# A change to a kernel

A Trainium2 kernel in raw Bass. Each change is traced through the code before it is run; then its result is given, and at the end why.

## The inputs

From the reference program:

~~~python
kernel_name = 'mk_hybrid_d1_jaxref_r4_37da21'
~~~

The reference program's inputs, by name, type and shape:

~~~text
L0_attn_a_x: float32 [2, 2048, 256]
L0_attn_a_Wqkv: float32 [256, 192]
L0_attn_a_Wout: float32 [64, 256]
L0_attn_a_bout: float32 [256]
L0_attn_b_Wq: float32 [256, 256]
L0_attn_b_bq: float32 [256]
L0_attn_b_Wk: float32 [256, 256]
L0_attn_b_bk: float32 [256]
L0_attn_b_Wv: float32 [256, 256]
L0_attn_b_bv: float32 [256]
L0_attn_b_Wo: float32 [256, 256]
L0_attn_b_bo: float32 [256]
L0_ffn_ln_gamma: float32 [256]
L0_ffn_ln_beta: float32 [256]
L0_ffn_abel_w: float32 [256, 256]
L0_ffn_abel_b: float32 [256]
L0_ffn_moe_gate_w: float32 [256, 8]
L0_ffn_moe_gate_b: float32 [8]
L0_ffn_ew1: float32 [8, 256, 512]
L0_ffn_eb1: float32 [8, 512]
L0_ffn_ew2: float32 [8, 512, 256]
L0_ffn_eb2: float32 [8, 256]
L0_ffn_gens: float32 [3, 256, 256]
L0_ffn_gc_w: float32 [512, 1]
L0_ffn_gc_b: float32 [1]
~~~

## The kernel

This version passes the check below. Parts that the changes do not touch are left out, as marked.

~~~python
from contextlib import ExitStack
import concourse.bass as bass
from concourse import mybir
F32, F32R, BF16, I32 = mybir.dt.float32, mybir.dt.float32r, mybir.dt.bfloat16, mybir.dt.int32
ACT, ALU, AX = mybir.ActivationFunctionType, mybir.AluOpType, mybir.AxisListType
P = 128
EPS = 1e-5
BANK = 512
LOWEST = -3.0e38
def build(nc, d, out):
    B, N, C = d["L0_attn_a_x"].shape
    HD = d["L0_attn_a_Wout"].shape[0]
    E, _, H = d["L0_ffn_ew1"].shape
    NROT = d["L0_ffn_gens"].shape[0]
    HEADS = 8
    DH = HD // HEADS
    T = B * N
    NT = T // P
    BT = N // P
    KC = C // P
    HC = H // P
    GT = BANK // P
    NG = NT // GT
    SLOTS = 2 * T // P + E - 1
    REGION = T + P
    CW = C + 2
# ... lines 27 to 32 stand in the diff
            return ctx.enter_context(nc.sbuf_tensor(name, shape, dt))
        taken = []
        def sem(name):
            taken.append(nc.alloc_semaphore(name))
            return taken[-1]
        def release(first):
            nc.clear_and_free_semaphores(taken[first:])
            del taken[first:]
            nc.all_engine_barrier()
        def under(name, shape, dt):
            with nc.sbuf_tensor(name, shape, dt) as t:
                return t
        low1_in = under("low1_in", [P, E, KC, H], F32)
        xs = sb("xs", [P, NT, C])
        keys = under("keys", [P, 2, KC, N], F32)
        rows = under("rows", [P, 2, 2, (KC + HC) * P], F32)
        xh = sb("xh", [P, NT, CW])
        values = under("values", [P, 2, BT, C], F32)
        low2_in = under("low2_in", [P, E, HC, C], F32)
        ab = sb("ab", [P, NT, C])
        ew1 = sb("ew1", [P, KC, E, H])
        queries = under("queries", [P, 2, KC, N], F32)
        ew2 = sb("ew2", [P, HC, E, C])
# ... lines 56 to 61 left out
        vbp = sb("vbp", [2 * QROW + 1, C], BF16)
        sel = sb("sel", [2 * QROW + E, E, P], BF16)
        wa = sb("wa", [P, KC, C])
        wvo = sb("wvo", [P, KC, C])
        qbias = sb("qbias", [P, KC])
        gam = sb("gam", [P, KC])
        ident = sb("ident", [P, P])
        identb = sb("identb", [P, P], BF16)
        causal = sb("causal", [P, P], BF16)
        tri = sb("tri", [P, P], BF16)
        onesb = sb("onesb", [P, P], BF16)
        onesf = sb("onesf", [1, P])
        mhalf = sb("mhalf", [P, 2 * GT])
        eidx = sb("eidx", [P, E])
        ebase = sb("ebase", [P, E])
        steps = sb("steps", [P, NT])
        sidx = sb("sidx", [P, SLOTS])
        zero = sb("zero", [P, CW])
        token = sb("token", [P, NT])
        ctxm = sb("ctxm", [HD + 1, B, C])
        wout = sb("wout", [HD, C])
        hmask = sb("hmask", [HD, HD])
        shares = under("shares", [P, 2, 2, BANK], F32)
# ... lines 85 to 91 stand in the diff
        xs_out = nc.dram_tensor("residual", (NG, P, GT * C), F32).ap()
        ab_out = nc.dram_tensor("dense", (NG, P, GT * C), F32).ap()
        x_in = sem("x_in")
        class Arena:
            def __init__(self, flat):
                self.flat, self.at = flat, 0
            def take(self, *shape, dt=F32, rows=P):
                n = 1
                for s in shape:
                    n *= s
                w = n if dt in (F32, I32) else (n + 1) // 2
                v = self.flat[0:rows, self.at:self.at + w]
                self.at += w
                assert self.at <= self.flat.shape[1], self.at
                if dt != F32:
                    v = v.bitcast(dt)
                if len(shape) == 2:
                    v = v.rearrange("p (a b) -> p a b", a=shape[0])
                if len(shape) == 3:
                    v = v.rearrange("p (a b c) -> p a b c", a=shape[0], b=shape[1])
                return v
        def flat(t):
            return t[:].rearrange("p a b -> p (a b)")
        wqkv = flat(ab)[:, NT * C - KC * 3 * HD:].rearrange("p (c n) -> p c n", c=KC)
        R = flat(xh)[:, 0:KC * C].rearrange("p (c j) -> p c j", c=KC)
# ... lines 117 to 126 left out
        def weights():
            a = Arena(flat(xh))
# ... lines 129 to 159 left out
            ti, ri, zi = a2.take(NT, dt=I32), a2.take(NT, dt=I32), a2.take(1, dt=I32)
            ji = a2.take(SLOTS, dt=I32)
            w_small, w_ew, w_gens, w_proj = sem("w_small"), sem("w_ew"), sem("w_gens"), sem("w_proj")
            zero_ok, zeroed = sem("zero_ok"), sem("blank_tile")
            consts, iotas, order = sem("consts"), sem("iotas"), sem("pool_order")
            drift_ok, ew1_ps, ew1_ok, abw_ps, rows_ok = sem("drift"), sem("ew1_ps"), sem("ew1_centred"), sem("abw_ps"), sem("bias_rows")
# ... lines 166 to 180 left out
            with nc.Block() as block:
                @block.sync
                def _(sp):
# ... lines 184 to 194 left out
                    assert len(small) == 11
# ... lines 196 to 211 left out
                        sp.dma_start(o, d[f"L0_attn_b_W{k}"].rearrange("(c p) n -> p c n", p=P)).then_inc(w_proj, 16)
                    for c in range(KC):
                        sp.dma_start(ew1[:, c, :, :], d["L0_ffn_ew1"][:, c * P:(c + 1) * P, :].rearrange("e p h -> p e h")
                                     ).then_inc(w_ew, 16)
                    for c in range(HC):
                        sp.dma_start(ew2[:, c, :, :], d["L0_ffn_ew2"][:, c * P:(c + 1) * P, :].rearrange("e p h -> p e h")
                                     ).then_inc(w_ew, 16)
                    sp.wait_ge(zero_ok, 2)
                    sp.dma_start(xg[E * REGION:E * REGION + P, :], zero[:]).then_inc(zeroed, 16)
                    sp.wait_ge(zeroed, 16)
                @block.gpsimd
                def _(pool):
                    n = 0
                    def then(ins):
                        nonlocal n
                        n += 1
                        ins.then_inc(order, 1)
                        pool.wait_ge(order, n)
                    def select(t, pattern, base, cm, op, fill):
                        return pool.affine_select(out=t, in_=t, compare_op=op, fill=fill, base=base, pattern=pattern,
                                                  channel_multiplier=cm)
                    pool.iota(ki, pattern=[[1, 24]], base=127, channel_multiplier=0).then_inc(iotas, 1)
                    pool.iota(ei, pattern=[[1, E]], base=-E, channel_multiplier=0).then_inc(iotas, 1)
# ... lines 235 to 241 stand in the diff
                    pool.memset(onesf[:], 1.0).then_inc(consts, 1)
                    then(pool.memset(eye, 0.0))
                    select(eye, [[P, KC], [-1, C]], 0, 1, ALU.not_equal, 1.0).then_inc(consts, 1)
# ... lines 245 to 251 stand in the diff
                    select(causal[:], [[-1, P]], 0, 1, ALU.is_ge, LOWEST).then_inc(consts, 1)
                    then(pool.memset(sel[:], 0.0))
                    for q in range(3):
                        then(select(sel[:], [[-1, E], [0, P]], -QROW * q, 1, ALU.not_equal, 1.0))
                    hm = hmask[:].rearrange("p (h e) -> p h e", h=HEADS)
                    then(pool.memset(hmask[:], 1.0))
                    then(select(hm, [[-DH, HEADS], [0, DH]], 0, 1, ALU.is_ge, 0.0))
                    then(select(hm, [[DH, HEADS], [0, DH]], DH - 1, -1, ALU.is_ge, 0.0))
                    pool.memset(onesb[:], 1.0).then_inc(consts, 1)
                    pool.memset(mhalf[:], -0.5).then_inc(consts, 1)
                    for t in (eb1p, eb2p, abbp, vbp):
                        pool.memset(t[:], 0.0).then_inc(consts, 1)
                @block.vector
                def _(v):
                    n = 0
                    def then(ins):
                        nonlocal n
                        n += 1
                        ins.then_inc(dve, 1)
                        v.wait_ge(dve, n)
                    def parts(o, src, width, rows):
                        r, q = rem[0:rows, 0:width], p2[0:rows, 0:width]
                        then(v.tensor_copy(o[0:rows, :], src))
                        then(v.tensor_tensor(r, src, o[0:rows, :], ALU.subtract))
                        then(v.tensor_copy(q, r))
                        then(v.tensor_copy(o[QROW:QROW + rows, :], q))
                        then(v.tensor_tensor(r, r, q, ALU.subtract))
                        return v.tensor_copy(o[2 * QROW:2 * QROW + rows, :], r)
                    v.wait_ge(iotas, 7)
# ... lines 281 to 284 left out
                    v.tensor_copy(token[:], ri)
# ... lines 286 to 318 left out
                    then(v.tensor_tensor(drift, bet, gam[:], ALU.subtract))
# ... lines 320 to 326 left out
                    parts(abbp, frow, C + E, 1).then_inc(rows_ok, 1)
                    v.wait_ge(zero_ok, 1)
                    v.tensor_copy(zero[:, C:C + 1], zi).then_inc(zero_ok, 1)
# ... lines 330 to 391 left out
                def _(pe):
# ... lines 393 to 447 left out
                    pe.wait_ge(rows_ok, 1)
# ... lines 449 to 480 left out
        def after(eng, semaphore, value):
            if not isinstance(value, int) or value >= 1:
                eng.wait_ge(semaphore, value)
        class Norm:
# ... lines 485 to 494 left out
            def statistics(self, v, n, tiles):
                u = n % self.ring
                st, dif, m2, var = self.st[n % 2], self.dif, self.m2, self.var
                for t in range(GT):
                    v.bn_stats(st[:, t, :], tiles[:, t, :]).then_inc(self.stats_ok, 1)
                v.wait_ge(self.stats_ok, GT * (n + 1))
                v.tensor_tensor(self.sum[u], st[:, :, 1], st[:, :, 4], ALU.add).then_inc(self.sums_ok, 1)
                v.tensor_tensor(dif, st[:, :, 1], st[:, :, 4], ALU.subtract).then_inc(self.sums_ok, 1)
# ... lines 503 to 515 left out
        qT = work[0:HD + 1, 0:T]
# ... lines 517 to 521 left out
        either = route.take(2 * SLOTS)
        texp, trow = (either[:, q * SLOTS:(q + 1) * SLOTS].bitcast(I32) for q in range(2))
        texpf = route.take(SLOTS)
        tails = route.take(E, dt=I32)
        def context():
# ... lines 527 to 540 left out
            fa = Arena(flat(xh)[:, KC * C:])
# ... lines 542 to 553 left out
            assert 2 * E == 2 * NG
            with nc.Block() as block:
# ... lines 556 to 573 left out
                def _(pool):
                    pool.memset(work[HD:HD + 1, 0:T], 1.0).then_inc(ones_ok, 1)
# ... lines 576 to 579 left out
                def _(v):
                    def rest_first(e):
                        v.wait_ge(high1_ok, KC * (e + 1))
                        after(v, st1[e % 2], 16 * (e // 2))
                        for c in range(KC):
                            v.tensor_tensor(rest1[e % 2][:, c], ew1[:, c, e, :], high1[e % 2][:, c], ALU.subtract).then_inc(rest1_ok, 1)
                    def rest_second(n):
# ... lines 587 to 589 left out
                        v.tensor_tensor(rest2[n % 4], bank[:, FY[n % 2], :].rearrange("p (h c) -> p h c", h=HH), ew2[:, hs, e, :],
                                        ALU.subtract).then_inc(rest2_ok, 1)
# ... lines 592 to 604 left out
                    for g in range(NG + 1):
# ... lines 606 to 609 left out
                        if g >= 1:
# ... lines 611 to 618 left out
                            v.tensor_tensor(k4, kps, cols(kmax.rearrange("p (t h) -> p t h", t=GT), DH), ALU.subtract
# ... lines 620 to 632 left out
                def _(act):
                    def turn(n):
# ... lines 635 to 644 left out
                    for g in range(NG + 1):
                        if g < NG:
# ... lines 647 to 650 left out
                            turn(2 * g)
# ... lines 652 to 663 left out
                        if g < NG:
                            folded(2 * g)
                            turn(2 * g + 1)
# ... lines 667 to 673 left out
                def _(pe):
                    def turn(n):
# ... lines 676 to 690 left out
                    for g in range(NG + 2):
                        if g < NG:
# ... lines 693 to 700 left out
                            turn(2 * g)
# ... lines 702 to 714 left out
                        if g < NG:
                            fold(2 * g)
                            turn(2 * g + 1)
# ... lines 718 to 732 left out
        def mixture(r):
            a = Arena(work[:, T:WORK - ROUTE])
# ... lines 735 to 738 left out
            m1, m2, i1 = (a.take(GT) for _ in range(3))
            posf = a.take(2, GT)
            i2 = posf[:, 0]
            mine = a.take(2, GT, E)
            eq, cand = mine[:, 0], mine[:, 1]
            cnt = [a.take(GT, E, dt=BF16) for _ in range(2)]
            run = [a.take(E, dt=BF16) for _ in range(2)]
            lg = [a.take(GT, E) for _ in range(2)]
            rt = Arena(work[:, 0:T])
            prod = rt.take(C, dt=BF16)
            ones, total = rt.take(NT), rt.take(E)
            done = rt.take(E, dt=I32)
            ntile, tincl, ends = rt.take(E), rt.take(E), rt.take(E)
            cmpn, cmpt, weight = rt.take(E, NT), rt.take(SLOTS, E - 1), rt.take(SLOTS, E - 1)
            tf, row, used = rt.take(SLOTS), rt.take(SLOTS), rt.take(SLOTS)
            z, gate, shut = ([rt.take(GT) for _ in range(2)] for _ in range(3))
            zz, gw2 = ([rt.take(GT, 2) for _ in range(2)] for _ in range(2))
            RING = 4
            x = Arena(flat(xh))
            x.take(2 * 2 * (KC + HC) * P)
            xr = [x.take(CW) for _ in range(RING)]
            xrT = [rows[:, u, :, 0:KC * P] for u in range(2)]
            hid = [x.take(H) for _ in range(2)]
            hidT = [rows[:, u, :, KC * P:] for u in range(2)]
# ... lines 763 to 768 stand in the diff
            if r == 0:
                att_ps, x1_ok = s("att_ps"), s("x1")
            nb_ok, xh_ok, res_ok = s("nb"), s("xh"), s("res")
            xT_ps, xT_ok, ab_ps, gelu_ok, lg_ok = s("xT_ps"), s("xT"), s("dense_ps"), s("gelu"), s("logits")
            dve, cnt_ok, rank_ps, pos_ok, slot_ok, rows_ok = (s("order"), s("cnt"), s("rank_ps"), s("pos"), s("slot"), s("rows"))
            run_ok, d_ok, ed_ok, tot_ps = s("run"), s("d"), s("ed"), s("tot_ps")
            zab_ok = s("zab")
# ... lines 776 to 782 stand in the diff
            spilled = [s(f"spilled{k}") for k in range(4)]
            BACK = 32 * NG // 4
            hidT_ps, hhigh_ok, hidT_ok, dn_ps, y_ok = s("hidT_ps"), s("hhigh"), s("hidT"), s("down_ps"), s("y")
            y_ld = [s(f"results_loaded{k}") for k in range(RING)]
            z_ok, ez_ok, gate_ok, y2_ok, xab_ok, y1_ok, x2_ok, o_st = (
                s("z"), s("ez"), s("gate"), s("y2"), s("xab"), s("y1"), s("x2"), s("stored"))
            sab_ok = s("shut_dense")
            FIRST = 2 * RING - 1
            TURNS = (SLOTS - 1 - FIRST) // RING
            HALF = GT // 2
            assert GT == 4
            TAIL = FIRST + TURNS * RING
            ranks = bank[:, 7, 0:GT * E].rearrange("p (t e) -> p t e", t=GT)
            logits = bank[:, 6, 0:GT * E].rearrange("p (t e) -> p t e", t=GT)
            tiles = lambda g: slice(g * GT, (g + 1) * GT)
            def over_tiles(eng, step=None, run=None):
                run = run or (lambda tiles: [step(*t) for t in tiles])
                run([(j, j % RING, j // RING) for j in range(FIRST)])
                with eng.Fori(0, TURNS) as i:
                    run([(i * RING + k, k % RING, i + k // RING) for k in range(FIRST, FIRST + RING)])
                run([(j, j % RING, j // RING) for j in range(TAIL, SLOTS)])
            def is_last(j):
                return isinstance(j, int) and j == SLOTS - 1
            with nc.Block() as block:
                @block.vector
                def _(v):
# ... lines 809 to 814 left out
                    def statistics(g):
# ... lines 816 to 820 left out
                            v.wait_ge(x1_ok, 2 * (g + 1))
                        nrm.statistics(v, g, xs[:, tiles(g), :])
                    def normalise(g):
                        u, q = g % 2, g % nrm.ring
                        v.wait_ge(nrm.root_ok, g + 1 if g < 4 else 3 + g // 2)
                        after(v, res_ok, GT * (g - 1))
                        for k in range(2):
                            v.scalar_tensor_tensor(nb[u][:, k, :], nrm.sum[q], -0.5, nrm.root[q][:, k, :], ALU.mult, ALU.mult
                                                   ).then_inc(nb_ok, 1)
                        v.tensor_scalar(c1[u], nrm.root[q][:, 0, :], 1.0, None, ALU.add).then_inc(nb_ok, 1)
                        v.wait_ge(nb_ok, 3 * (g + 1))
                        for t in range(GT):
                            v.tensor_scalar(xh[:, g * GT + t, 0:C], xs[:, g * GT + t, :], nrm.root[q][:, 1, t:t + 1],
                                            nb[u][:, 1, t:t + 1], ALU.mult, ALU.add).then_inc(xh_ok, 1)
                    eb = eidx[:].unsqueeze(1).to_broadcast([P, GT, E])
                    def best(src, m, i, onehot):
                        then(v.tensor_reduce(m, src, AX.X, ALU.max))
                        then(v.tensor_tensor(eq, src, cols(m, E), ALU.is_ge))
                        then(v.tensor_tensor(cand, eq, eb, ALU.mult))
                        then(v.tensor_reduce(i, cand, AX.X, ALU.min))
                        then(v.tensor_tensor(onehot, eb, cols(i, E), ALU.is_equal))
                    def choose(g):
                        found = lg[g % 2]
# ... lines 844 to 850 stand in the diff
                        v.tensor_tensor(cnt[g % 2], oh1, oh2, ALU.add).then_inc(cnt_ok, 1)
                        v.tensor_tensor(dtop[:, tiles(g)], m2, m1, ALU.subtract).then_inc(d_ok, 1)
                        v.wait_ge(cnt_ok, g + 1)
                        csum = found[:, 0]
                        then(v.tensor_reduce(csum, cnt[g % 2].rearrange("p t e -> p e t"), AX.X, ALU.add))
                        v.tensor_tensor(run[(g + 1) % 2], run[g % 2], csum, ALU.add).then_inc(run_ok, 1)
                        v.wait_ge(run_ok, g + 1)
                    def locate(g):
                        v.wait_ge(rank_ps, g + 1)
                        pos = lg[g % 2]
                        v.tensor_tensor(pos, ranks,
                                        ebase[:].unsqueeze(1).to_broadcast([P, GT, E]), ALU.add).then_inc(pos_ok, 1)
                        v.wait_ge(pos_ok, g + 1)
                        then(v.tensor_tensor(mine, oh[:, :, tiles(g), :], pos.unsqueeze(1).to_broadcast([P, 2, GT, E]), ALU.mult))
                        then(v.tensor_reduce(posf, mine, AX.X, ALU.add))
                        v.tensor_copy(slot[:, :, tiles(g)], posf).then_inc(slot_ok, 1)
                    def dense_gate(g):
                        v.wait_ge(gelu_ok, g + 1)
                        for t in range(g * GT, (g + 1) * GT):
                            after(v, zab_ok, t)
                            v.scalar_tensor_tensor(prod, ab[:, t, :], 1.0, gcw[:, 1, :], ALU.mult, ALU.mult,
                                                   accum_out=zab[:, t:t + 1]).then_inc(zab_ok, 1)
                    LATE = {NG // 2: (0,), NG // 2 + 1: (1,), NG // 2 + 2: (2, 3)}
                    assert NG == 8
# ... lines 875 to 901 left out
                    sx = cols(sidx[:], E - 1)
                    then(v.tensor_tensor(cmpt, sx, tincl[:, 0:E - 1].unsqueeze(1).to_broadcast([P, SLOTS, E - 1]), ALU.is_ge))
                    then(v.tensor_reduce(texpf, cmpt, AX.X, ALU.add))
                    v.tensor_copy(texp, texpf).then_inc(texp_ok, 1)
                    then(v.tensor_tensor(weight, cmpt, ntile[:, 0:E - 1].unsqueeze(1).to_broadcast([P, SLOTS, E - 1]), ALU.mult))
                    then(v.tensor_reduce(row, weight, AX.X, ALU.add))
                    then(v.tensor_tensor(row, sidx[:], row, ALU.subtract))
                    then(v.tensor_scalar(tf, texpf, float(REGION), float(-E * REGION), ALU.mult, ALU.add))
                    then(v.scalar_tensor_tensor(row, row, float(P), tf, ALU.mult, ALU.add))
                    then(v.tensor_scalar(used, sidx[:], tincl[:, E - 1:E], None, ALU.is_lt))
                    then(v.tensor_tensor(row, row, used, ALU.mult))
                    then(v.tensor_scalar(row, row, float(E * REGION), None, ALU.add))
                    v.tensor_copy(trow, row).then_inc(texp_ok, 1)
                    v.tensor_scalar(done, tincl, 1.0, None, ALU.max).then_inc(texp_ok, 1)
                    v.wait_ge(ed_ok, 1)
                    then(v.tensor_scalar(wts[:, :, 0], dtop, 1.0, None, ALU.add))
                    then(v.reciprocal(wts[:, :, 0], wts[:, :, 0]))
                    then(v.tensor_tensor(wts[:, :, 1], dtop, wts[:, :, 0], ALU.mult))
                    for g in range(NG // 2, NG):
                        dense_gate(g)
                    v.wait_ge(zab_ok, NT)
                    def copy_x(j, k, turn):
                        v.wait_ge(xhigh_ok, j + 1)
# ... lines 925 to 935 stand in the diff
                        after(v, zy_ok, j)
                        y = yr[k % RING]
                        v.scalar_tensor_tensor(junk, y[:, 0:C], 1.0, gcw[:, 0, :], ALU.mult, ALU.mult,
                                               accum_out=y[:, C:C + 1]).then_inc(zy_ok, 1)
                    def step(j, k, turn):
                        if not is_last(j):
                            copy_x(j + 1, k + 1, turn)
                        v.wait_ge(hhigh_ok, j + 1)
                        after(v, dn_ps, j - 1)
                        q = hidT[k % 2]
                        v.tensor_tensor(f32r(q[:, 1]), bank[:, 4 + k % 2, :], q[:, 0], ALU.subtract).then_inc(hidT_ok, 1)
# ... lines 947 to 955 stand in the diff
                        nonlocal n
                        n += 1
                        ins.then_inc(dve, 1)
                    def results(g, t):
                        if 0 <= g < NG:
                            q, i = res[g % RING], g * GT + t
                            v.wait_ge(y2_ok, i + 1)
                            v.scalar_tensor_tensor(q[:, t, 0, 0:C], q[:, t, 0, 0:C], gw2[g % 2][:, t, 0:1], q[:, t, 1, 0:C],
                                                   ALU.mult, ALU.add).then_inc(y1_ok, 1)
                    def dense_part(g, h):
                        if g >= 0:
                            v.wait_ge(sab_ok, GT * g + HALF * (h + 1))
                            i = slice(g * GT + h * HALF, g * GT + (h + 1) * HALF)
                            v.tensor_tensor(xs[:, i, :], xs[:, i, :], ab[:, i, :], ALU.add).then_inc(xab_ok, 1)
                    def whole(g, h):
                        if g >= 0:
                            v.wait_ge(xab_ok, 2 * g + h + 1)
                            v.wait_ge(y1_ok, GT * g + HALF * (h + 1))
                            i = slice(g * GT + h * HALF, g * GT + (h + 1) * HALF)
                            o = xs[:, i, :]
                            v.tensor_tensor(o, o, res[g % RING][:, h * HALF:(h + 1) * HALF, 0, 0:C], ALU.add).then_inc(x2_ok, 1)
                    for g in range(NG + 2):
                        u = g % 2
                        if g < NG:
                            v.wait_ge(y_ld[g % RING], 16 * (g // RING + 1))
                            v.wait_ge(spilled[g % 4], BACK + 32 * (g // 4 + 1))
                            then(v.tensor_tensor(zz[u], res[g % RING][:, :, :, C], wts[:, tiles(g), :], ALU.mult))
                            small(v.tensor_reduce(z[u], zz[u], AX.X, ALU.add))
                            dense_part(g - 2, 0)
                            results(g - 1, 0)
                            v.wait_ge(dve, n)
                            small(v.scalar_tensor_tensor(z[u], z[u], gcb[:], zab[:, tiles(g)], ALU.add, ALU.add))
                            dense_part(g - 2, 1)
                            results(g - 1, 1)
                            v.wait_ge(dve, n)
                            v.tensor_scalar(z[u], z[u], -87.0, None, ALU.max).then_inc(z_ok, 1)
                            results(g - 1, 2)
                            results(g - 1, 3)
# ... lines 994 to 1001 left out
                            v.tensor_tensor(gw2[u], wts[:, tiles(g), :], cols(gate[u], 2), ALU.mult).then_inc(gate_ok, 1)
                            v.tensor_tensor(shut[u], z[u], gate[u], ALU.mult).then_inc(gate_ok, 1)
                            v.wait_ge(gate_ok, 2 * (g + 1))
                        else:
                            for h in range(2):
                                dense_part(g - 2, h)
                            for t in range(GT):
                                results(g - 1, t)
# ... lines 1010 to 1012 left out
                def _(pool):
                    for g in range(4):
                        nrm.roots(pool, g)
                    for h in range(NG):
                        if h % 2 == 1 and h + 3 < NG:
                            nrm.roots(pool, h + 3, 2)
                        pool.wait_ge(rows_ok, 2 * (h + 1))
                        pool.wait_ge(slot_ok, h + 1)
                        for t in range(h * GT, (h + 1) * GT):
                            for k in range(2):
                                pool.indirect_dma_start(out=xg, out_offset=bass.IndirectOffsetOnAxis(ap=slot[:, k, t:t + 1], axis=0),
                                                        in_=xh[:, t, :], in_offset=None).then_inc(scat, 16)
                    pool.wait_ge(texp_ok, 2)
                    pool.wait_ge(padded, 16 * E)
                    pool.wait_ge(scat, 16 * 2 * NT)
                    def fetch(j):
                        at = pool.value_load(trow[0:1, j:j + 1], min_val=0, max_val=E * REGION)
                        pool.dma_start(xr[j % RING], xg[bass.ds(at, P), :]).then_inc(x_ld[j % RING], 16)
                    for j in range(RING):
                        fetch(j)
                    for j in range(SLOTS):
                        if j + RING < SLOTS:
                            pool.wait_ge(back_ok, j + 1)
# ... lines 1036 to 1044 stand in the diff
                        sp.wait_ge(res_ok, GT * (g + 1))
                        sp.dma_start(xs_out[g], xs[:, tiles(g), :].rearrange("p t c -> p (t c)")).then_inc(spilled[g % 4], 16)
                        sp.wait_ge(gelu_ok, g + 1)
                        sp.dma_start(ab_out[g], ab[:, tiles(g), :].rearrange("p t c -> p (t c)")).then_inc(spilled[g % 4], 16)
                    def fetch_weights(e):
                        after(sp, low_ld, WEIGHTS * e)
                        sp.wait_ge(spilled[e % 4], 32 * (e // 4 + 1))
                        sp.wait_ge(zab_ok, GT * (e + 1))
                        sp.dma_start(low1_in[:, e].rearrange("p c h -> p (c h)"), low1[e]).then_inc(low_ld, 16)
                        sp.dma_start(low2_in[:, e].rearrange("p h c -> p (h c)"), low2[e]).then_inc(low_ld, 16)
                        if r == 1:
                            sp.dma_start(ew2[:, :, e, :], high2[e].rearrange("p (h c) -> p h c", h=HC)).then_inc(low_ld, 16)
                    assert E == NG
                    EARLY = 2
                    for g in range(NG):
                        spill(g)
                        if 0 <= g - 3 < EARLY:
                            fetch_weights(g - 3)
                    sp.wait_ge(tails_ok, 1)
                    for e in range(E):
                        at = sp.value_load(tails[0:1, e:e + 1], min_val=e * REGION, max_val=e * REGION + T)
                        sp.dma_start(xg[bass.ds(at, P), :], zero[:]).then_inc(padded, 16)
                    sp.wait_ge(x_ld[RING - 1], 16)
                    for e in range(EARLY, E):
                        fetch_weights(e)
                    sp.wait_ge(texp_ok, 3)
                    for g in range(NG):
                        if g < E - 1:
                            sp.wait_ge(dn_ps, sp.value_load(done[0:1, g:g + 1], min_val=1, max_val=SLOTS))
                        else:
                            sp.wait_ge(dn_ps, SLOTS)
# ... lines 1076 to 1082 stand in the diff
                        sp.dma_start(res[g % RING].rearrange("p t k c -> p t (k c)"), y[:, tiles(g), :]).then_inc(y_ld[g % RING], 16)
                    if r == 1:
                        o = out.rearrange("b (n p) c -> p (b n) c", p=P)
                        for g in range(NG):
                            sp.wait_ge(x2_ok, 2 * (g + 1))
                            sp.dma_start(o[:, tiles(g), :], xs[:, tiles(g), :]).then_inc(o_st, 16)
                        sp.wait_ge(o_st, 16 * NG)
                @block.scalar
                def _(act):
                    for g in range(NG + 1):
                        if g < NG:
                            act.wait_ge(xT_ps, g + 1)
                            after(act, ab_ps, g - 1)
                            raised(act, xT[g % 2].rearrange("p c n -> p (c n)"), psum(2, 2)).then_inc(xT_ok, 1)
                            act.wait_ge(xh_ok, GT * (g + 1))
                            for t in range(GT):
                                act.activation(xs[:, g * GT + t, :], xs[:, g * GT + t, :], ACT.Identity, scale=c1[g % 2][:, t:t + 1],
                                               bias=nb[g % 2][:, 0, t:t + 1]).then_inc(res_ok, 1)
                            act.wait_ge(lg_ps, g + 1)
                            after(act, slot_ok, g - 1)
                            copy(act, lg[g % 2], logits).then_inc(lg_ok, 1)
                        if g >= 1:
                            act.wait_ge(ab_ps, g)
                            act.activation(ab[:, tiles(g - 1), :].rearrange("p t c -> p (t c)"), psum(4, 2), ACT.Gelu
                                           ).then_inc(gelu_ok, 1)
                    act.wait_ge(d_ok, NG)
# ... lines 1109 to 1115 stand in the diff
                        after(act, up_ps, j - 1)
                        raised(act, f32r(xrT[k % 2][:, 0]), bank[:, k % 2, 0:C]).then_inc(xhigh_ok, 1)
                    def step(j, k, turn):
                        act.wait_ge(up_ps, j + 1)
                        after(act, hidT_ps, j - 1)
                        act.activation(hid[k % 2], bank[:, 2 + k % 2, :], ACT.Gelu).then_inc(hid_ok, 1)
                        if not is_last(j):
                            high_x(j + 1, k + 1)
                        act.wait_ge(hidT_ps, j + 1)
                        after(act, dn_ps, j - 1)
                        copy(act, f32r(hidT[k % 2][:, 0]), bank[:, 4 + k % 2, :]).then_inc(hhigh_ok, 1)
                        if not isinstance(j, int) or j >= 1:
                            copy_y(j - 1, (k - 1) % RING, turn if k >= 1 else turn - 1)
                    high_x(0, 0)
                    over_tiles(act, step)
                    copy_y(SLOTS - 1, (SLOTS - 1) % RING, (SLOTS - 1) // RING)
                    for g in range(NG + 1):
                        h = g - 1
                        if g >= 1:
                            act.wait_ge(gate_ok, 2 * (h + 1))
                            for t in range(GT):
                                copy(act, res[h % RING][:, t, 1, 0:C], res[h % RING][:, t, 1, 0:C], gw2[h % 2][:, t, 1:2]).then_inc(y2_ok, 1)
                        if g < NG:
# ... lines 1139 to 1145 left out
                def _(pe):
# ... lines 1147 to 1153 left out
                    def turn(g):
                        pe.wait_ge(xh_ok, GT * (g + 1))
                        after(pe, xT_ok, g)
                        for c in range(KC):
                            for t in range(GT):
                                last = pe.transpose(bank[:, 2 + c, t * P:(t + 1) * P], xh[:, g * GT + t, c * P:(c + 1) * P], ident[:])
# ... lines 1160 to 1192 left out
                    for g in range(NG + 1):
                        if g < NG:
                            turn(g)
# ... lines 1196 to 1221 left out
                    def turn_x(j, k, turn):
                        pe.wait_ge(x_ld[k % RING], turn * 16 + 16)
                        after(pe, xrT_ok, j - 1)
                        for c in range(KC):
                            last = pe.transpose(bank[:, k % 2, c * P:(c + 1) * P], xr[k % RING][:, c * P:(c + 1) * P], ident[:])
# ... lines 1227 to 1252 left out
                    def run_tiles(run):
# ... lines 1254 to 1257 left out
                        for j, k, turn in run:
                            behind = before is not None
                            ahead = up(j, k, e, [] if is_last(j) else [j + 1])
                            if not is_last(j):
                                turn_x(j + 1, k + 1, turn + (k + 1) // RING)
# ... lines 1263 to 1273 left out
                    last_expert = expert(SLOTS - 1)
                    down_first(SLOTS - 1, SLOTS - 1, last_expert)
                    down_second(SLOTS - 1, SLOTS - 1, last_expert)
        def attention():
# ... lines 1278 to 1282 left out
            assert pw.at <= 2 * N
# ... lines 1284 to 1296 left out
            assert KC * C == BANK
# ... lines 1298 to 1305 left out
            with nc.Block() as block:
# ... lines 1307 to 1311 left out
                def _(v):
# ... lines 1313 to 1322 left out
                    def low_keys(g):
                        m = slice(g % GB * BANK, (g % GB + 1) * BANK)
                        v.wait_ge(khigh_ok, g + 1)
                        v.tensor_tensor(f32r(keys[:, 1, :, m]), bank[:, 0:2, :], keys[:, 0, :, m], ALU.subtract).then_inc(klow_ok, 1)
                    def low_queries_values(g):
# ... lines 1328 to 1330 left out
                        for c in range(KC):
                            v.scalar_tensor_tensor(f32r(queries[:, 1, c, m]), bank[:, 2 + c, :], qbias[:, c:c + 1], queries[:, 0, c, m],
                                                   ALU.add, ALU.subtract).then_inc(q_ok, 1)
                        v.wait_ge(vhigh_ok, g + 1)
                        ts = slice(l * GT, (l + 1) * GT)
                        v.tensor_tensor(f32r(values[:, 1, ts, :].rearrange("p t c -> p (t c)")), psum(4, 2),
                                        values[:, 0, ts, :].rearrange("p t c -> p (t c)"), ALU.subtract).then_inc(v_ok, 1)
                    def low_shares(n, some):
                        b, i = n // BT, n % BT
                        for c in range(i // GT + 1)[some]:
# ... lines 1341 to 1343 left out
                            v.tensor_tensor(f32r(shares[:, k % 2, 1, 0:wd]), bank[:, 4 + k % 2, 0:wd], shares[:, k % 2, 0, 0:wd],
                                            ALU.subtract).then_inc(pT_ok, 1)
                    for b in range(B):
# ... lines 1347 to 1349 left out
                        for q in (WA, WVO):
                            v.wait_ge(whigh_ok, 2 * b + q + 1)
                            v.tensor_tensor(f32r(shares[:, q, 1, :]), flat(weights_in[q]), shares[:, q, 0, :], ALU.subtract).then_inc(wlow_ok, 1)
# ... lines 1353 to 1408 left out
                def _(pe):
# ... lines 1410 to 1430 left out
                    def turn(b, i, c):
# ... lines 1432 to 1447 left out
                    for b in range(B):
# ... lines 1449 to 1479 left out
                        for i in range(BT + 1):
                            turned = (i - 1) // GT + 1
                            if i >= 1:
                                pe.wait_ge(exp_ok, b * BT + i)
                                for c in range(min(2, turned)):
                                    turn(b, i - 1, c)
                            if i < BT:
                                scores(b, i)
                            if i >= 1:
                                for c in range(turned):
                                    weigh(b, i - 1, c)
                                    if c + 2 < turned:
                                        turn(b, i - 1, c + 2)
# ... lines 1493 to 1504 left out
def kernel(**inputs):
# ... lines 1506 to 1511 left out
    for name in _INS:
        a = _np.ascontiguousarray(inputs[name])
        arrays[f"in_{name}_dram"] = a
        aps[name] = nc.dram_tensor(f"in_{name}_dram", a.shape, _mybir.dt.from_np(a.dtype), kind="ExternalInput").ap()
    shape = arrays["in_L0_attn_a_x_dram"].shape
    out = nc.dram_tensor("out_0_dram", shape, _mybir.dt.float32, kind="ExternalOutput").ap()
    build(nc, aps, out)
    r = _run(nc, [arrays], core_ids=[0])
    return r.results[0]["out_0_dram"]
~~~

## The check

Each version is built for the chip and then run in the instruction-level simulator with its race detector on. The run must end, and the outputs must be finite and agree with the reference within bounds. A version can fail by a data race, a semaphore race, a deadlock, NaN or inf, wrong values, a read of memory that it has not written, or a refusal by the build. The simulator fills memory that was never written with NaN and refuses most reads of bytes that still belong to an earlier tile.

## Change 1, to the kernel above

~~~diff
--- before.py
+++ after.py
@@ -27,6 +27,7 @@
     WORK = 7168
     ROUTE = 669
     QROW = 32
+    DUMPS = 4
     ctx = ExitStack()
     with ctx:
         def sb(name, shape, dt=F32):
@@ -85,7 +86,7 @@
         work = sb("work", [P, WORK])
         bank = ctx.enter_context(nc.psum_tensor("bank", [P, 8, BANK], F32))
         xg = nc.dram_tensor("slots_in", (E * REGION + P, CW), F32).ap()
-        yg = nc.dram_tensor("results", (2 * T + 2 * P, CW), F32).ap()
+        yg = nc.dram_tensor("results", (2 * T + 2 * P * DUMPS, CW), F32).ap()
         low1 = nc.dram_tensor("low1", (E, P, KC * H), F32).ap()
         low2 = nc.dram_tensor("low2", (E, P, HC * C), F32).ap()
         high2 = nc.dram_tensor("high2", (E, P, HC * C), F32).ap()
@@ -235,7 +236,7 @@
                     pool.iota(bi, pattern=[[REGION, E]], base=0, channel_multiplier=0).then_inc(iotas, 1)
                     pool.iota(ti, pattern=[[P, NT]], base=0, channel_multiplier=0).then_inc(iotas, 1)
                     pool.iota(ri, pattern=[[2 * P, NT]], base=0, channel_multiplier=2).then_inc(iotas, 1)
-                    pool.iota(zi, pattern=[[0, 1]], base=2 * T, channel_multiplier=2).then_inc(iotas, 1)
+                    pool.iota(zi, pattern=[[0, 1]], base=2 * T + 2 * P * (DUMPS - 1), channel_multiplier=2).then_inc(iotas, 1)
                     pool.iota(ji, pattern=[[1, SLOTS]], base=0, channel_multiplier=0).then_inc(iotas, 1)
                     then(pool.memset(ident[:], 0.0))
                     select(ident[:], [[-1, P]], 0, 1, ALU.not_equal, 1.0).then_inc(consts, 1)
@@ -245,7 +246,7 @@
                     then(pool.memset(identb[:], 0.0))
                     select(identb[:], [[-1, P]], 0, 1, ALU.not_equal, 1.0).then_inc(consts, 1)
                     then(pool.memset(zero[:], 0.0))
-                    pool.memset(zero[:, C + 1:], -1.0).then_inc(zero_ok, 1)
+                    pool.memset(zero[:, C + 1:], -2.0 * P * DUMPS).then_inc(zero_ok, 1)
                     then(pool.memset(tri[:], 1.0))
                     select(tri[:], [[1, P]], 0, -1, ALU.is_gt, 0.0).then_inc(consts, 1)
                     then(pool.memset(causal[:], 0.0))
@@ -763,6 +764,8 @@
             yr = [x.take(CW) for _ in range(RING)]
             junk = x.take(C)
             back = [x.take(1, dt=I32) for _ in range(RING)]
+            spot = [x.take(1) for _ in range(RING)]
+            assert RING == DUMPS
             cb = Arena(flat(xh))
             res = [cb.take(GT, 2 * CW).rearrange("p t (k c) -> p t k c", k=2) for _ in range(RING)]
             s = lambda name: sem(f"m{r}_" + name)
@@ -776,7 +779,8 @@
             lg_ps = s("logits_ps")
             tails_ok, padded, texp_ok, scat = s("tails"), s("padded"), s("texp"), s("scattered")
             x_ld = [s(f"x_loaded{k}") for k in range(RING)]
-            y_st, back_ok, zy_ok = s("y_scattered"), s("back"), s("zy")
+            y_st = [s(f"y_scattered{k}") for k in range(RING)]
+            spot_ok, back_ok, zy_ok = s("spot"), s("back"), s("zy")
             xrT_ps, xhigh_ok, xrT_ok, up_ps, hid_ok = s("xrT_ps"), s("xhigh"), s("xrT"), s("up_ps"), s("hid")
             low_ld = s("weights_loaded")
             WEIGHTS = 48 if r == 1 else 32
@@ -844,7 +848,8 @@
                         oh1, oh2 = oh[:, 0, tiles(g), :], oh[:, 1, tiles(g), :]
                         v.wait_ge(lg_ok, g + 1)
                         best(found, m1, i1, oh1)
-                        v.tensor_copy(xh[:, tiles(g), C], token[:, tiles(g)]).then_inc(rows_ok, 1)
+                        v.scalar_tensor_tensor(xh[:, tiles(g), C], token[:, tiles(g)], float(E), i1, ALU.subtract, ALU.subtract
+                                               ).then_inc(rows_ok, 1)
                         v.tensor_scalar(xh[:, tiles(g), C + 1], i1, float(E), None, ALU.add).then_inc(rows_ok, 1)
                         then(v.scalar_tensor_tensor(found, oh1, LOWEST, found, ALU.mult, ALU.add))
                         best(found, m2, i2, oh2)
@@ -925,11 +930,14 @@
                         after(v, up_ps, j - 1)
                         q = xrT[k % 2]
                         v.scalar_tensor_tensor(f32r(q[:, 1]), bank[:, k % 2, 0:C], 1.0, q[:, 0], ALU.add, ALU.subtract).then_inc(xrT_ok, 1)
-                    def route_back(j, k):
+                    def route_back(j, k, turn):
                         b = k % RING
-                        after(v, y_st, 16 * (j - RING + 1))
+                        after(v, y_st[b], 16 * turn)
                         e = texpf[:, j:j + 1] if isinstance(j, int) else texpf[:, bass.ds(j, 1)]
-                        v.scalar_tensor_tensor(back[b], xr[b][:, C + 1:], e, xr[b][:, C:C + 1], ALU.not_equal, ALU.add
+                        v.scalar_tensor_tensor(spot[b], xr[b][:, C + 1:], -2.0 * P * b, xr[b][:, C:C + 1], ALU.max, ALU.add
+                                               ).then_inc(spot_ok, 1)
+                        v.wait_ge(spot_ok, j + 1)
+                        v.scalar_tensor_tensor(back[b], xr[b][:, C + 1:], e, spot[b], ALU.not_equal, ALU.add
                                                ).then_inc(back_ok, 1)
                     def gate_part(j, k):
                         v.wait_ge(y_ok, j + 1)
@@ -947,9 +955,9 @@
                         if not isinstance(j, int) or j >= 1:
                             gate_part(j - 1, k - 1)
                         if not is_last(j):
-                            route_back(j + 1, k + 1)
+                            route_back(j + 1, k + 1, turn + (k + 1) // RING)
                     copy_x(0, 0, 0)
-                    route_back(0, 0)
+                    route_back(0, 0, 0)
                     over_tiles(v, step)
                     gate_part(SLOTS - 1, SLOTS - 1)
                     def small(ins):
@@ -1036,9 +1044,8 @@
                             fetch(j + RING)
                         pool.wait_ge(zy_ok, j + 1)
                         pool.wait_ge(back_ok, j + 1)
-                        after(pool, y_st, 16 * j)
                         pool.indirect_dma_start(out=yg, out_offset=bass.IndirectOffsetOnAxis(ap=back[j % RING], axis=0),
-                                                in_=yr[j % RING], in_offset=None).then_inc(y_st, 16)
+                                                in_=yr[j % RING], in_offset=None).then_inc(y_st[j % RING], 16)
                 @block.sync
                 def _(sp):
                     def spill(g):
@@ -1076,7 +1083,8 @@
                         sp.wait_ge(spilled[g % 4], BACK + 32 * (g // 4))
                         for o, i in ((xs, xs_out), (ab, ab_out)):
                             sp.dma_start(o[:, tiles(g), :].rearrange("p t c -> p (t c)"), i[g]).then_inc(spilled[g % 4], 16)
-                    sp.wait_ge(y_st, 16 * SLOTS)
+                    for k in range(RING):
+                        sp.wait_ge(y_st[k], 16 * len(range(k, SLOTS, RING)))
                     y = yg[0:2 * T, :].rearrange("(t p k) c -> p t (k c)", p=P, k=2)
                     for g in range(NG):
                         after(sp, x2_ok, 2 * (g - RING + 1))
@@ -1109,7 +1117,7 @@
                     act.activation(dtop, dtop, ACT.Exp).then_inc(ed_ok, 1)
                     def copy_y(j, k, turn):
                         act.wait_ge(dn_ps, j + 1)
-                        after(act, y_st, 16 * (j - RING + 1))
+                        after(act, y_st[k], 16 * turn)
                         copy(act, yr[k % RING][:, 0:C], bank[:, 6 + k % 2, 0:C]).then_inc(y_ok, 1)
                     def high_x(j, k):
                         act.wait_ge(xrT_ps, j + 1)
~~~

### Trace

1. Hunks in order.
   - `DUMPS = 4` is new.
   - `yg` grows from `2 * T + 2 * P` to `2 * T + 2 * P * DUMPS` rows.
   - The `zi` iota base rises by `2 * P * (DUMPS - 1)`.
   - Column `C + 1` of `zero` becomes `-2.0 * P * DUMPS`.
   - `spot`, four words of `xh`, joins arena `x`, with an assert on RING.
   - `y_st` becomes four semaphores and `spot_ok` is new.
   - `choose` writes column C of `xh` from `token` and `i1`.
   - `route_back` takes `turn` and gains an op and a wait; its two callers pass the turn.
   - The pool loses `after(pool, y_st, 16 * j)`.
   - SP waits on four semaphores, and `copy_y` waits on `y_st[k]`.

2. Shapes. `KC * C == BANK` gives C = 256 and KC = 2, so CW = 258. The four-bank-wide halves of `hidT` give HC = 4 and H = 512. NG = 8 and GT = 4 give NT = 32 and T = 4096. E = NG = 8, so SLOTS = 64 + 7 = 71. FIRST = 7, TURNS = 63 // 4 = 15 and TAIL = 67.

3. Space for `spot`. `xh` holds 32 * 258 = 8256 words. Arena `x` takes 3072 + 1032 + 1024 + 1032 + 256 + 4 = 6420 words, and `spot` ends at 6424, so the assert in `take` holds. `spot` follows `back`, so no earlier view moves. `assert RING == DUMPS` is 4 == 4.

4. What does column C hold now? `eidx` starts at -E, so `i1` is e1 - 8. The new op gives (token - 8) - (e1 - 8) = token - e1, exact in fp32. Column C + 1 is `i1 + E` = e1. `i1` is complete before the read, because every op of `best` goes through `then`. The next overwrite of `i1` comes after many waited ops on VectorE.

5. What does `spot` yield for a token row? max(e1, -256 b) = e1 for every b in 0..3, as e1 is at least 0. Then e1 + token - e1 = token, where token is 2 * (128 t + p). `back` adds 0 if the slot's expert is e1 and 1 otherwise, so the row is 2 * tok or 2 * tok + 1 as before. The -0.0 immediate at b = 0 does not change the sum.

6. And for a padding row? Column C is 8192 + 768 + 2p and column C + 1 is -1024. The max gives -256 b, so `spot` is 8960 - 256 b + 2p. -1024 is unequal to any expert, so 1 is added. At b = 0, p = 127 the row is 9215; at b = 3, p = 0 it is 8193. `yg` has 8192 + 1024 = 9216 rows, numbered to 9215, so all are in bounds. Adjacent b ranges are 256 apart and span 255, so they are disjoint. Within one tile the padding rows come from distinct partitions of `zero`. SP reads only `yg[0:2 * T]`.

7. Are scatters on `yg` now able to collide? The removed wait serialised all of them, which mattered since dump rows were shared. Slots j and j + 1 now have different b, and token rows are each written once. Slots j and j + 4 share dump rows: scatter j + 4 waits `back_ok` at j + 5, which comes after `after(v, y_st[b], 16 * turn)`. For slot 4, turn is 1 and the value 16 means scatter 0 has landed. The Trainium skill says only the full 16 shows that a DMA has landed, and that DMAs through one engine are otherwise unordered; the chain waits for the full count. It also wants one semaphore per in-flight slot: at most one scatter per `y_st[b]` is in flight, so no mixed increments can meet a wait.

8. Turn arithmetic. In the first run `step` gets j, j % 4, j // 4. At j = 3, k = 3 the call is `route_back(4, 4, 1)`, b = 0. In the loop with i = 0, k = 7 gives j = 7, k % 4 = 3, turn 1, so slot 8 gets turn 2 and waits 32: scatters 0 and 4. At i = 14, k = 10 gives j = 66, k % 4 = 2, turn 16, so slot 67 waits 256 on `y_st[3]`: scatters 3 to 63, which are 16. At j = 69 the call is slot 70, k = 2, turn 17, value 272: scatters 2 to 66, which are 17. All agree.

9. `copy_y`. At j = 4, k = 0, turn 1 the call is (3, 3, 0), with no wait. At j = 8 (k = 0, turn 2) it is (7, 3, 1), value 16, scatter 3. The final call is (70, 2, 17), scatters 2 to 66. So ScalarE overwrites `yr[b]` only after its former scatter; VectorE's write of column C follows through `y_ok`.

10. Does the read of `spot` see fresh data? The Trainium skill warns that a same-engine read on VectorE can be stale without a semaphore. `v.wait_ge(spot_ok, j + 1)` stands between, with one increment per call, in slot order. Rewriting `spot[b]` follows the `y_st[b]` wait, which implies the earlier `back` op ended.

11. Are `spot` words free at the first write? Words 6420 to 6423 lie in tile 24 of `xh`, a scatter source. `route_back(0, 0, 0)` follows `copy_x(0, 0, 0)`, which waits on `xhigh_ok`, fed from `turn_x`, which waits on `x_ld`, whose fetch is issued after `pool.wait_ge(scat, 16 * 2 * NT)`. `res` later covers all of `xh`, but SP first waits for every scatter, each of which follows its `back` op.

12. Is `xr[b]` refilled under the new reader? `fetch(j + RING)` waits `back_ok` at j + 1, and the `spot` op ended before the `back` op was issued.

13. SP's final counts: range lengths 18, 18, 18, 17 sum to 71, each times 16. Each is reached exactly.

14. Deadlock? `route_back(j + 1)` needs scatter j - 3, which needs `zy_ok` at j - 2 from `gate_part(j - 3)`, issued on VectorE a step or more earlier. The pool reaches scatter j - 3 after `fetch(j + 1)`, needing only `back_ok` at j - 2. No cycle.

15. Operands: `spot[b]` and both `xr` columns are [P, 1] fp32 in SBUF, the scalar is an immediate, and only `back` writes int32. `zero` column C + 1 is filled before `zero_ok` and before SP stores it. Four more semaphores a round stay small against the 256 on the core, of which some are reserved.

16. Left-out lines could name `y_st` or the old -1 marker; none printed does. The riskiest new access is overlapping scatters into `yg`, closed by disjoint dump ranges and `after(v, y_st[b], 16 * turn)`. The forecast is a pass.

Verdict before the run: it passes the check (chance of passing: 90 in 100).

### Result

The version passed the check. It also gave the right result on a Trainium2 chip.

## Why change 1 passed

A near version failed with a data race:

~~~text
RaceCondition: Single-core race (core 0)
WRITE(results) without proper synchronization with prior op WRITE(results) that updates m0_y_scattered2 to 272, but this WRITE only waited on m0_y_scattered2 >= 256 since its last clear or decrement (2 increments before that are not counted). Both are SDMA packets (numbered per (queue, engine) ring, over the whole run, in the order their producers registered them): prior is packet #201 on SWDGE queue 0 (qPoolDynamic) engine 9; current is packet #202 on SWDGE queue 0 (qPoolDynamic) engine 0: different SDMA engines of one queue, and nothing but a waited semaphore orders packets across engines. R [cut]
[cut]
~~~

From that version to this one (the hunks that bear on the fault; 2 others are left out):

~~~diff
--- before.py
+++ after.py
@@ -28,4 +28,5 @@
     ROUTE = 669
     QROW = 32
+    DUMPS = 4
     ctx = ExitStack()
     with ctx:
@@ -86,5 +87,5 @@
         bank = ctx.enter_context(nc.psum_tensor("bank", [P, 8, BANK], F32))
         xg = nc.dram_tensor("slots_in", (E * REGION + P, CW), F32).ap()
-        yg = nc.dram_tensor("results", (2 * T + 2 * P, CW), F32).ap()
+        yg = nc.dram_tensor("results", (2 * T + 2 * P * DUMPS, CW), F32).ap()
         low1 = nc.dram_tensor("low1", (E, P, KC * H), F32).ap()
         low2 = nc.dram_tensor("low2", (E, P, HC * C), F32).ap()
@@ -236,5 +237,5 @@
                     pool.iota(ti, pattern=[[P, NT]], base=0, channel_multiplier=0).then_inc(iotas, 1)
                     pool.iota(ri, pattern=[[2 * P, NT]], base=0, channel_multiplier=2).then_inc(iotas, 1)
-                    pool.iota(zi, pattern=[[0, 1]], base=2 * T, channel_multiplier=2).then_inc(iotas, 1)
+                    pool.iota(zi, pattern=[[0, 1]], base=2 * T + 2 * P * (DUMPS - 1), channel_multiplier=2).then_inc(iotas, 1)
                     pool.iota(ji, pattern=[[1, SLOTS]], base=0, channel_multiplier=0).then_inc(iotas, 1)
                     then(pool.memset(ident[:], 0.0))
@@ -246,5 +247,5 @@
                     select(identb[:], [[-1, P]], 0, 1, ALU.not_equal, 1.0).then_inc(consts, 1)
                     then(pool.memset(zero[:], 0.0))
-                    pool.memset(zero[:, C + 1:], -1.0).then_inc(zero_ok, 1)
+                    pool.memset(zero[:, C + 1:], -2.0 * P * DUMPS).then_inc(zero_ok, 1)
                     then(pool.memset(tri[:], 1.0))
                     select(tri[:], [[1, P]], 0, -1, ALU.is_gt, 0.0).then_inc(consts, 1)
@@ -846,5 +849,6 @@
                         v.wait_ge(lg_ok, g + 1)
                         best(found, m1, i1, oh1)
-                        v.tensor_copy(xh[:, tiles(g), C], token[:, tiles(g)]).then_inc(rows_ok, 1)
+                        v.scalar_tensor_tensor(xh[:, tiles(g), C], token[:, tiles(g)], float(E), i1, ALU.subtract, ALU.subtract
+                                               ).then_inc(rows_ok, 1)
                         v.tensor_scalar(xh[:, tiles(g), C + 1], i1, float(E), None, ALU.add).then_inc(rows_ok, 1)
                         then(v.scalar_tensor_tensor(found, oh1, LOWEST, found, ALU.mult, ALU.add))
@@ -931,5 +935,8 @@
                         after(v, y_st[b], 16 * turn)
                         e = texpf[:, j:j + 1] if isinstance(j, int) else texpf[:, bass.ds(j, 1)]
-                        v.scalar_tensor_tensor(back[b], xr[b][:, C + 1:], e, xr[b][:, C:C + 1], ALU.not_equal, ALU.add
+                        v.scalar_tensor_tensor(spot[b], xr[b][:, C + 1:], -2.0 * P * b, xr[b][:, C:C + 1], ALU.max, ALU.add
+                                               ).then_inc(spot_ok, 1)
+                        v.wait_ge(spot_ok, j + 1)
+                        v.scalar_tensor_tensor(back[b], xr[b][:, C + 1:], e, spot[b], ALU.not_equal, ALU.add
                                                ).then_inc(back_ok, 1)
                     def gate_part(j, k):
~~~

The easiest place to break was the padding rows of `yg`, since the removed `after(pool, y_st, 16 * j)` had put every scatter behind the one before it.

The near version already had the per-slot semaphores, but `zi` based at `2 * T` and the marker -1.0 sent every slot's padding to rows 8193 to 8447. Its message: a write to `results` had waited `m0_y_scattered2` only to 256, while the prior write takes it to 272. 272 is the 17th scatter of slot class 2, tile 66; the current write is likely tile 67, which reaches 256 through the `route_back` of tile 66. The message does not name the tiles.

Here `spot` takes max(-1024, -256 b) for padding, so class b writes rows 8961 - 256 b to 9215 - 256 b, disjoint for b = 0 to 3. Token rows get e1 + (token - e1), the old value. Tiles four apart share dump rows, and `after(v, y_st[b], 16 * turn)` holds the later one until the earlier has landed.

The rule comes from the message, and a skill page agrees: only a waited semaphore orders packets across DMA engines.

The trace in hindsight. Steps 6 and 7 decided it: disjoint dump ranges, and the full-count wait for tiles that share one. Step 2 has one false phrase, "four-bank-wide halves of `hidT`": each half is 512 fp32, one bank, as it is subtracted from `bank[:, 4 + k % 2, :]`; HC = 4 still follows. The other numbers recount: 6424 words of 8256, rows 8193 to 9215, tiles 67 and 70 waiting for 256 and 272, and 18 + 18 + 18 + 17 = 71. Step 4 leans on a left-out copy into `eidx`, step 11 on a left-out increment after `turn_x`, and step 16 left open unseen uses of `y_st` and the marker; the pass leaves no fault shown there.

To carry over. When one semaphore that serialised scatters is split by ring slot, check every destination row that two slots can both name, padding rows included: give each its own range per slot, or a wait for the earlier scatter's full count.
